# A change to a kernel

A Trainium2 kernel in raw Bass. Each change is traced through the code before it is run; then its result is given, and at the end why.

## The inputs

The reference program's inputs, by name, type and shape:

~~~text
L0_attn_hidden_states: float32 [8, 1024, 256]
L0_attn_cos: float32 [256, 16]
L0_attn_sin: float32 [256, 16]
L0_attn_wq: float32 [256, 256]
L0_attn_bq: float32 [256]
L0_attn_wk: float32 [256, 256]
L0_attn_wv: float32 [256, 256]
L0_attn_bv: float32 [256]
L0_attn_wo: float32 [256, 256]
L0_attn_bo: float32 [256]
L0_ffn_gate_w: float32 [16, 256]
L0_ffn_Wg: float32 [16, 512, 256]
L0_ffn_Wu: float32 [16, 512, 256]
L0_ffn_Wd: float32 [16, 256, 512]
L0_ffn_Ws_g: float32 [512, 256]
L0_ffn_Ws_u: float32 [512, 256]
L0_ffn_Ws_d: float32 [256, 512]
~~~

## The kernel

This version passes the check below. Parts that the changes do not touch are left out, as marked.

~~~python
import concourse.bass as bass
from concourse import mybir
from contextlib import ExitStack
F32 = mybir.dt.float32
BF16 = mybir.dt.bfloat16
FR = mybir.dt.float32r
I32 = mybir.dt.int32
U32 = mybir.dt.uint32
ALU = mybir.AluOpType
ACT = mybir.ActivationFunctionType
AX = mybir.AxisListType
P = 128
QUAD = 32
EPS = 1e-5
NEWTON_STEPS = 3
RSQRT_MAGIC = float(0x5F3759DF)
D, F, E = 256, 512, 16
class Tally:
    def __init__(self, sem, base=0):
        self.sem, self.base, self.n = sem, base, 0
    def inc(self, instruction):
        instruction.then_inc(self.sem, 1)
        self.n += 1
    def wait(self, engine):
        engine.wait_ge(self.sem, self.base + self.n)
def rsqrt_step(nc, k, y, tmp, half, var):
    if k == 0:
        return nc.vector.tensor_scalar(tmp, var, EPS, None, ALU.add)
    if k == 1:
        nc.vector.tensor_scalar(half, tmp, -0.5, None, ALU.mult)
        return nc.vector.tensor_scalar(y.bitcast(I32), tmp.bitcast(I32), 1, None, ALU.logical_shift_right)
    if k == 2:
        return nc.vector.tensor_scalar(y.bitcast(I32), y.bitcast(I32), -1.0, RSQRT_MAGIC, ALU.mult, ALU.add)
    if k % 3 == 0:
        return nc.vector.tensor_tensor(tmp, y, y, ALU.mult)
    if k % 3 == 1:
        return nc.vector.tensor_tensor(tmp, tmp, half, ALU.mult)
    return nc.vector.scalar_tensor_tensor(y, tmp, 1.5, y, ALU.add, ALU.mult)
RSQRT_STEPS = 3 + 3 * NEWTON_STEPS
def three(nc, out, hi, lo, stationary, moving, first, last):
    a_hi, a_lo = hi[0][stationary], lo[0][stationary]
    b_hi, b_lo = hi[1][moving], lo[1][moving]
    nc.tensor.matmul(out, a_hi, b_hi, start=first, stop=False)
    nc.tensor.matmul(out, a_hi, b_lo, start=False, stop=False)
    return nc.tensor.matmul(out, a_lo, b_hi, start=False, stop=last)
def attention(nc, d, ident, SC, B):
    H, NH, HD = 256, 16, 16
    T = 1024
    TT = T // P
    G = NH // 4
    KH = H // P
    STEPS = G * 2 * TT
    UNITS = 2 * G
    LEAD, LAG = 12, 2
    ROPE_TILES = 2
    ROT = 4
    RING = 3
    P_STEPS = 3
    LAST = B * STEPS
    CHECKS = 32 * UNITS * B
    TILES = (6, 7, 0, 1, 2, 3, 4, 5)
    BESIDE = {0: (-1, "aot", 0, 0), 1: (-1, "aot", 1, 0), 3: (0, "v", 7),
# ... lines 63 to 74 left out
    FIRST = {61: (1, "v", 0), 52: (1, "v", 1), 53: (1, "v", 2), 55: (1, "v", 3),
             58: (1, "v", 4), 59: (1, "v", 5), 60: (1, "v", 6), }
    def beside(V):
        b, S = V // STEPS, V % STEPS
        out = []
        if V >= 11 and S % 8 == 3:
            unit = (V - 11) // 8
            out.append(("ot", unit // UNITS, unit % UNITS))
        table = BESIDE if V >= 0 else FIRST
        if S in table:
            more, kind, *rest = table[S]
            if 0 <= b + more < B:
                out.append((kind, b + more, *rest))
        return out
    HEAD = ([("xt", 0, h, half) for half in range(2) for h in range(KH)]
            + [(n, 0, i) for i in TILES for n in ("q", "k")]
            + [("bo",)])
    TAIL = ([("ot", B - 1, UNITS - 1)] + [("aot", B - 1, h, half) for half in range(2) for h in range(KH)]
            + [("proj", B - 1, i) for i in range(TT)] + [("x2t", B - 1, h, half) for half in range(2) for h in range(KH)]
            + [("lg", B - 1, n) for n in range(4)])
    ORDER = HEAD + [item for V in range(-LEAD, LAST)
                    for item in ([("ex", V, j) for j in range(4)] if V >= 0 else []) + beside(V)] + TAIL
    PLACE = {item: n for n, item in enumerate(ORDER)}
    assert len(PLACE) == len(ORDER)
    def done(item):
        return PLACE[item] + 1
    def check(m):
        unit, n = m // 32, m % 32
        return unit, (2, 3, 0, 1)[n % 4], n // 4 % 2, 4 * (unit % 2) + n // 8
    ctx = ExitStack()
    with ctx:
        def sb(name, shape, dt):
            return ctx.enter_context(nc.sbuf_tensor("sb_" + name, shape, dt))
        def sem(name):
            return ctx.enter_context(nc.semaphore(name))
        WH = sb("WH", [P, KH, 4 * H], FR)
        WL = sb("WL", [P, KH, 4 * H], FR)
# ... lines 112 to 116 left out
        QS = [sb(f"QS{n}", [P, H], F32) for n in range(2)]
# ... lines 118 to 120 left out
        XA = sb("XA", [P, TT, H], F32)
        XR = sb("XR", [P, TT, H], F32)
        XN2 = sb("XN2", [P, TT, H], F32)
        XH = sb("XH", [P, KH, T], FR)
        XL = sb("XL", [P, KH, T], FR)
        XT = sb("XT", [P, KH, T], F32)
        AH = sb("AH", [P, KH, T], FR)
        AL = sb("AL", [P, KH, T], FR)
        QP = [sb(f"QP{n}", [P, G, TT, 4, QUAD], BF16) for n in range(2)]
        KP = sb("KP", [P, G, TT, 4, QUAD], BF16)
        QT = [sb(f"QT{g}", [P, T], BF16) for g in range(G)]
        KT = [sb(f"KT{g}", [P, T], BF16) for g in range(G)]
        VA = [sb(f"VA{n}", [P, TT, NH, QUAD], F32) for n in range(2)]
        PR = [sb(f"PR{n}", [P, 4, 512], F32) for n in range(P_STEPS)]
        OT = sb("OT", [P, 512], F32)
        AR = sb("AR", [P, 16, HD + 1], F32)
        AO = sb("AO", [P, TT, H], F32)
        W_raw = AO[:].rearrange("p a c -> p (a c)").rearrange("p (k n) -> p k n", k=KH)
        PJ = [sb(f"PJ{n}", [P, H], F32) for n in range(4)]
        LG = sb("LG", [P, TT, E], F32)
        MX = sb("MX", [P, 2, 2, 4, 4], F32)
        rest = sb("rest", [P, 4, 4], F32)
        RD = sb("RD", [P, 16], F32)
        stats = sb("stats", [P, TT, 6], F32)
        mv = [sb(f"mv{n}", [P, TT, 2], F32) for n in range(2)]
        rstd = [sb(f"rstd{n}", [P, TT], F32) for n in range(2)]
        nt1 = sb("nt1", [P, TT], F32)
        nt2 = sb("nt2", [P, TT], F32)
        minus_half = sb("minus_half", [P, TT], F32)
        spread = sb("spread", [P, TT], F32)
        refine = sb("refine", [P, TT], F32)
# ... lines 152 to 158 left out
        ring = [ctx.enter_context(nc.psum_tensor(f"ring{i}", [P, 512], F32)) for i in range(RING)]
        rot = [ctx.enter_context(nc.psum_tensor(f"rot{i}", [P, 512], F32)) for i in range(ROT)]
        pv_bank = ctx.enter_context(nc.psum_tensor("pv", [P, 512], F32))
# ... lines 162 to 170 left out
        wl_ready = sem("wl_ready")
        const_ready = sem("const_ready")
        fills = sem("fills")
        bias_ready = sem("bias_ready")
        bo_ready = sem("bo_ready")
        rstd_ready = [sem(f"rstd_ready{n}") for n in range(2)]
        mv_ready = [sem(f"mv_ready{n}") for n in range(2)]
        xn_ready = [sem(f"xn_ready{h}") for h in range(2)]
        xn2_ready = [sem(f"xn2_ready{h}") for h in range(2)]
        xs_ready = sem("xs_ready")
        as_ready = sem("as_ready")
        x1_ready = sem("x1_ready")
        rope_done = sem("rope_done")
# ... lines 184 to 199 left out
        pool_own = sem("pool_own")
        N_CONST = 7
        block = ctx.enter_context(nc.Block())
        @block.sync
        def _(sp):
            def rows(name, b):
                return d[name][bass.ds(b * T, T), :].rearrange("(i p) h -> p i h", p=P)
            sp.dma_start(XA[:], rows("x", 0)).then_inc(xa_in, 16)
            sp.dma_start(ident[:], d["ident"]).then_inc(ident_in, 16)
            for n, name in enumerate(("wq", "wk", "wv", "wo")):
# ... lines 210 to 217 left out
            def load_next(b):
                sp.wait_ge(rot_done, done(("xt", b - 1, 1, 1)))
                sp.dma_start(XA[:], rows("x", b)).then_inc(xa_in, 16)
            def store_x1(b):
                sp.wait_ge(x1_ready, TT * (b + 1))
                sp.dma_start(rows("out", b), XR[:]).then_inc(x1_out, 16)
            def store_xn2(b):
                for h in range(2):
                    sp.wait_ge(xn2_ready[h], 2 * (b + 1))
                sp.dma_start(rows("xn2", b), XN2[:]).then_inc(xn2_out, 16)
            def store_turned(b):
                sp.wait_ge(rot_done, done(("x2t", b, KH - 1, 1)))
                sp.dma_start(d["xn2T"][bass.ds(b * H, H), :].rearrange("(k p) t -> p k t", p=P), XT[:]).then_inc(xt2_out, 16)
            def turn_heads(b, g):
                sp.wait_ge(rope_done, 2 * ROPE_TILES * (b + 1))
                sp.wait_ge(q_biased, TT * (b + 1))
                sp.wait_ge(rot_done, done(("k", b, 5)))
                if b:
                    sp.wait_ge(rot_full, done(("ex", STEPS * (b - 1) + 16 * g + 15, 3)))
                for A, out in ((QP[b % 2], QT[g]), (KP, KT[g])):
                    sp.dma_start_transpose(out[:].rearrange("p (m t) -> p m t", t=P),
                                           A[:, g].rearrange("p t j c -> p (t j c)")).then_inc(qk_turned[g], 16)
            def turn_maxima(unit):
                b, g, qh = unit // UNITS, unit % UNITS // 2, unit % 2
                sp.wait_ge(parts_ready, unit + 1)
                sp.dma_start_transpose(QT[g][:, 512 * qh:512 * qh + 512].rearrange("p (m t) -> p m t", t=P),
                                       QP[b % 2][:, g, 4 * qh:4 * qh + 4].rearrange("p t j c -> p (t j c)")
                                       ).then_inc(q2_turned[unit % 2], 16)
            sp.dma_start(XR[:], rows("x", 0)).then_inc(xr_in, 16)
            load_next(1)
            for g in range(G):
                turn_heads(0, g)
            turn_maxima(0)
            for b in range(B):
# ... lines 252 to 263 left out
                if b:
                    store_xn2(b - 1)
                    sp.wait_ge(x1_out, 16 * b)
                    sp.wait_ge(xn2_out, 16 * b)
                    sp.dma_start(XR[:], rows("x", b)).then_inc(xr_in, 16)
                turn_maxima(n + 6)
                if b < B - 1:
# ... lines 271 to 284 left out
        def _(pool):
            own = Tally(pool_own)
            own.inc(nc.gpsimd.memset(minus_half[:], -0.5))
            for n in range(2):
                own.inc(nc.gpsimd.memset(VA[n][:], 0.0))
                own.wait(pool)
                nc.gpsimd.memset(VA[n][:, :, :, HD:HD + 1], 1.0).then_inc(fills, 1)
            def rope(b):
                pool.wait_ge(rot_done, done(("k", b, 7)))
                pool.wait_ge(q_biased, TT * b + 2)
                for n, A in enumerate((QP[b % 2], KP)):
# ... lines 296 to 298 left out
                    def over(c, t, lo, hi):
                        return c[:, t, lo:hi].unsqueeze(1).unsqueeze(1).to_broadcast([P, G, 4, hi - lo])
                    for t in range(ROPE_TILES):
# ... lines 302 to 304 left out
                        own.inc(nc.gpsimd.tensor_tensor(rt2[:, t, :, :, h:HD], a[:, :, :, 0:h], over(sinb, t, h, HD), ALU.mult))
                    own.wait(pool)
                    for t in range(ROPE_TILES):
                        a = A[:, :, TT - ROPE_TILES + t, :, 0:HD]
                        nc.gpsimd.tensor_tensor(a, rt1[:, t], rt2[:, t], ALU.add).then_inc(rope_done, 1)
            def clear_maxima(b):
                own.inc(nc.gpsimd.memset(QP[b % 2][:].rearrange("p g t j c -> p (g t j) c")[:, :, HD:HD + 3], 0.0))
                own.wait(pool)
            def split_maxima(unit):
                b, g, qh = unit // UNITS, unit % UNITS // 2, unit % 2
# ... lines 315 to 317 left out
                own.inc(nc.gpsimd.tensor_copy(to[0], whole))
                own.wait(pool)
                own.inc(nc.gpsimd.tensor_tensor(rest[:], whole, to[0], ALU.subtract))
                own.wait(pool)
                own.inc(nc.gpsimd.tensor_copy(to[1], rest[:]))
                own.wait(pool)
                own.inc(nc.gpsimd.tensor_tensor(rest[:], rest[:], to[1], ALU.subtract))
                own.wait(pool)
                nc.gpsimd.tensor_copy(to[2], rest[:]).then_inc(parts_ready, 1)
            def split(item, hi, lo, ready):
                _, b, h, half = item
                c = slice(512 * half, 512 * half + 512)
                pool.wait_ge(rot_done, done(item))
                own.inc(nc.gpsimd.tensor_copy(hi[:, h, c], XT[:, h, c]))
                own.wait(pool)
                nc.gpsimd.tensor_tensor(lo[:, h, c], XT[:, h, c], hi[:, h, c].bitcast(F32), ALU.subtract).then_inc(ready, 1)
            def bias_q(b, i):
                pool.wait_ge(rot_done, done(("q", b, i)))
                n = TILES.index(i)
                out = QP[b % 2][:, :, i, :, 0:HD]
                nc.gpsimd.tensor_tensor(out, QS[n % 2][:].rearrange("p (g j c) -> p g j c", j=4, c=HD),
                                        b_q[:].rearrange("p (g j c) -> p g j c", j=4, c=HD), ALU.add).then_inc(q_biased, 1)
            def add_projection(b, i):
                pool.wait_ge(rot_done, done(("proj", b, i)))
                pool.wait_ge(bias_ready, TT // 2 * (b + 1))
                nc.gpsimd.tensor_tensor(XR[:, i, :], XR[:, i, :], PJ[i % 4][:], ALU.add).then_inc(x1_ready, 1)
            def add_bias(b, n):
                pool.wait_ge(xr_in, 16 * (b + 1))
                x = XR[:, 2 * n:2 * n + 2, :]
                nc.gpsimd.tensor_tensor(x, x, b_o[:].unsqueeze(1).to_broadcast([P, 2, H]), ALU.add).then_inc(bias_ready, 1)
            def inverse_root(n, count):
                y = rstd[n]
                pool.wait_ge(mv_ready[n], count)
                own.inc(nc.gpsimd.tensor_scalar(spread[:], mv[n][:, :, 1], EPS, None, ALU.add))
                own.wait(pool)
                own.inc(nc.gpsimd.tensor_tensor(y[:], spread[:], minus_half[:], ALU.pow))
                own.wait(pool)
                own.inc(nc.gpsimd.tensor_tensor(refine[:], y[:], y[:], ALU.mult))
                own.wait(pool)
                own.inc(nc.gpsimd.tensor_tensor(refine[:], refine[:], spread[:], ALU.mult))
                own.wait(pool)
                own.inc(nc.gpsimd.tensor_scalar(refine[:], refine[:], -0.5, 1.5, ALU.mult, ALU.add))
                own.wait(pool)
                nc.gpsimd.tensor_tensor(y[:], y[:], refine[:], ALU.mult).then_inc(rstd_ready[n], 1)
            def normalise(n, b, out, src, ready, quarter):
                pool.wait_ge(rstd_ready[n], b)
                i = slice(2 * quarter, 2 * quarter + 2)
                shape = [P, 2, H]
                own.inc(nc.gpsimd.tensor_tensor(out[:, i, :], src[:, i, :], mv[n][:, i, 0:1].to_broadcast(shape),
                                                ALU.subtract))
                own.wait(pool)
                nc.gpsimd.tensor_tensor(out[:, i, :], out[:, i, :], rstd[n][:, i].unsqueeze(2).to_broadcast(shape),
                                        ALU.mult).then_inc(ready[quarter // 2], 1)
            def scale(unit):
                b, g, qh = unit // UNITS, unit % UNITS // 2, unit % 2
                pool.wait_ge(recip_ready, unit + 1)
                nc.gpsimd.tensor_tensor(
                    AO[:, 4 * qh:4 * qh + 4, 64 * g:64 * g + 64].rearrange("p t (j c) -> p t j c", c=HD),
                    AR[:, :, 0:HD].rearrange("p (t j) c -> p t j c", j=4),
                    RD[:].rearrange("p (t j) -> p t j", j=4).unsqueeze(3).to_broadcast([P, 4, 4, HD]),
                    ALU.mult).then_inc(ao_ready, 1)
            pool.wait_ge(ident_in, 16)
            pool.wait_ge(const_in, 16 * N_CONST)
# ... lines 381 to 385 left out
            pool.wait_ge(rot_done, done(("bo",)))
            nc.gpsimd.tensor_tensor(b_o[:], b_o[:], PJ[0][:], ALU.add).then_inc(bo_ready, 1)
            pool.wait_ge(bo_ready, 1)
            for n in range(TT // 2):
                add_bias(0, n)
            split_maxima(0)
            for V in range(LAST):
# ... lines 393 to 404 left out
                        split(item, XH, XL, xs_ready)
                    elif item[0] == "q":
                        bias_q(b + 1, item[2])
                if more and b and S == 10:
                    clear_maxima(b + 1)
                if more and S == 7:
                    inverse_root(0, b + 1)
                if b and S == 27:
                    inverse_root(1, b)
                if more and 13 <= S <= 16:
                    normalise(0, b + 2, XA, XA, xn_ready, S - 13)
                if more and S == 29:
                    rope(b + 1)
# ... lines 418 to 423 left out
        def _(dve):
            own = Tally(dve_own)
            for A in (*QP, KP):
                own.inc(nc.vector.memset(A[:], 0.0))
            own.wait(dve)
            own.inc(nc.vector.memset(KP[:].rearrange("p g t j c -> p (g t j) c")[:, :, HD:HD + 3], -1.0))
            def gather_stats(src, tiles):
                for i in tiles:
                    own.inc(nc.vector.bn_stats(stats[:, i, :], src[:, i, :]))
            def merge_stats(n, tiles, last=False):
                own.wait(dve)
                for i in tiles:
                    step = nc.vector.bn_aggr(mv[n][:, i, :], stats[:, i, :])
                    if last and i == tiles[-1]:
                        step.then_inc(mv_ready[n], 1)
                    else:
                        own.inc(step)
            def newton(n, k):
                own.wait(dve)
                step = rsqrt_step(nc, k, rstd[n][:], nt1[:], nt2[:], mv[n][:, :, 1])
                if k == RSQRT_STEPS - 1:
                    step.then_inc(rstd_ready[n], 1)
                else:
                    own.inc(step)
            def normalise(n, b, out, src, ready):
                dve.wait_ge(rstd_ready[n], b)
                for i in range(TT):
                    step = nc.vector.tensor_scalar(out[:, i, :], src[:, i, :], mv[n][:, i, 0:1], rstd[n][:, i:i + 1],
                                                   ALU.subtract, ALU.mult)
                    if i % 2:
                        step.then_inc(ready[i // (TT // 2)], 1)
            def split(item, hi, lo, ready):
                _, b, h, half = item
                c = slice(512 * half, 512 * half + 512)
                dve.wait_ge(rot_done, done(item))
                own.inc(nc.vector.tensor_copy(hi[:, h, c], XT[:, h, c]))
                own.wait(dve)
                nc.vector.tensor_tensor(lo[:, h, c], XT[:, h, c], hi[:, h, c].bitcast(F32), ALU.subtract).then_inc(ready, 1)
            def maximum(m):
                unit, j, half, qt = check(m)
                dve.wait_ge(ring_full, m + 1)
                nc.vector.reduce_max(MX[:, unit % 2, half, j, qt % 4:qt % 4 + 1], ring[m % RING][:], AX.X
                                     ).then_inc(ring_done, 1)
            def join_halves(unit):
                dve.wait_ge(ring_done, 32 * (unit + 1))
                nc.vector.tensor_tensor(MX[:, unit % 2, 0], MX[:, unit % 2, 0], MX[:, unit % 2, 1],
                                        ALU.max).then_inc(maxima_ready, 1)
            def weighted(unit):
                dve.wait_ge(rot_done, done(("ot", unit // UNITS, unit % UNITS)))
                nc.vector.reciprocal(RD[:], AR[:, :, HD]).then_inc(recip_ready, 1)
            def shift_logits(b):
                dve.wait_ge(rot_done, done(("lg", b, 3)))
                own.inc(nc.vector.reduce_max(top[:], LG[:], AX.X))
                own.wait(dve)
                nc.vector.tensor_tensor(shifted[:], LG[:], top[:].unsqueeze(2).to_broadcast([P, TT, E]),
                                        ALU.subtract).then_inc(shifted_ready, 1)
            def finish_gates(b):
                dve.wait_ge(powers_ready, b + 1)
                own.inc(nc.vector.reduce_sum(total[:], powers[:], AX.X))
                own.wait(dve)
                own.inc(nc.vector.reciprocal(total[:], total[:]))
                own.wait(dve)
                own.inc(nc.vector.tensor_tensor(SC[:, :, b * E:b * E + E], powers[:],
                                                total[:].unsqueeze(2).to_broadcast([P, TT, E]), ALU.mult))
            dve.wait_ge(xa_in, 16)
            gather_stats(XA, range(TT))
            merge_stats(0, range(TT))
            for k in range(RSQRT_STEPS):
                newton(0, k)
            normalise(0, 1, XA, XA, xn_ready)
            dve.wait_ge(ident_in, 16)
            dve.wait_ge(const_in, 16 * N_CONST)
            nc.vector.tensor_copy(cosb[:], cs_in[:, 0])
            nc.vector.tensor_copy(bv[:], bv_in[:].unsqueeze(2).to_broadcast([P, KH, P]))
            own.inc(nc.vector.tensor_copy(sinb[:], cs_in[:, 1]))
            own.wait(dve)
            nc.vector.tensor_scalar(sinb[:, :, 0:HD // 2], sinb[:, :, 0:HD // 2], -1.0, None,
                                    ALU.mult).then_inc(const_ready, 1)
            dve.wait_ge(wh_ready, 1)
            nc.vector.tensor_tensor(WL[:], W_raw[:], WH[:].bitcast(F32), ALU.subtract).then_inc(wl_ready, 1)
            for item in HEAD[:4]:
                split(item, XH, XL, xs_ready)
            for V in range(-LEAD, LAST):
# ... lines 507 to 516 left out
                    maximum(m + 3)
                    if m % 32 == 28:
                        join_halves(m // 32)
                if more and S <= 3:
                    if S == 0:
                        dve.wait_ge(xa_in, 16 * (b + 2))
                    gather_stats(XA, (2 * S, 2 * S + 1))
                if more and S == 4:
                    for h in range(2):
                        dve.wait_ge(xn_ready[h], 2 * (b + 1))
                if more and S in (4, 5):
                    merge_stats(0, range(4 * (S - 4), 4 * (S - 3)), S == 5)
                if prev and 21 <= S <= 24:
                    dve.wait_ge(x1_ready, TT * (b - 1) + 2 * (S - 20))
                    gather_stats(XR, (2 * (S - 21), 2 * (S - 21) + 1))
                if prev and S == 25:
                    for h in range(2):
                        dve.wait_ge(xn2_ready[h], 2 * (b - 1))
                    merge_stats(1, range(TT), True)
                if prev and S == 52:
                    shift_logits(b - 1)
                if prev and S == 55:
                    finish_gates(b - 1)
            for unit in range((LAST - 13) // 8 + 1, UNITS * B):
                weighted(unit)
            for item in TAIL[1:5]:
                split(item, AH, AL, as_ready)
            for i in range(TT):
                dve.wait_ge(bias_ready, TT // 2 * B)
                dve.wait_ge(rot_done, done(("proj", B - 1, i)))
                nc.vector.tensor_tensor(XR[:, i, :], XR[:, i, :], PJ[i % 4][:], ALU.add).then_inc(x1_ready, 1)
            for h in range(2):
                dve.wait_ge(xn2_ready[h], 2 * (B - 1))
            for i in range(4):
                dve.wait_ge(x1_ready, TT * (B - 1) + 2 * i + 2)
                gather_stats(XR, (2 * i, 2 * i + 1))
            merge_stats(1, range(TT))
            for k in range(RSQRT_STEPS):
                newton(1, k)
            dve.wait_ge(xn2_out, 16 * (B - 1))
            normalise(1, B, XN2, XR, xn2_ready)
            shift_logits(B - 1)
            finish_gates(B - 1)
        @block.scalar
        def _(act):
            act.wait_ge(w_in, 64)
            nc.scalar.copy(WH[:], W_raw[:]).then_inc(wh_ready, 1)
            def empty(item):
                n = PLACE[item]
                R = rot[n % ROT]
# ... lines 567 to 607 left out
                elif kind == "proj":
                    _, b, i = item
                    if TT * b + i >= 4:
                        act.wait_ge(x1_ready, TT * b + i - 3)
                    elif i == 0:
                        act.wait_ge(bo_ready, 1)
# ... lines 614 to 620 left out
            def evacuate(unit):
                act.wait_ge(pv_done, 8 * (unit + 1))
                nc.scalar.copy(OT[:], pv_bank[:]).then_inc(ot_ready, 1)
            def gate_powers(b):
                act.wait_ge(shifted_ready, b + 1)
                nc.scalar.activation(powers[:], shifted[:], ACT.Exp).then_inc(powers_ready, 1)
# ... lines 627 to 645 left out
        def _(pe):
            pe.wait_ge(ident_in, 16)
            def bank(item):
                n = PLACE[item]
                if n >= ROT:
                    pe.wait_ge(rot_done, n - ROT + 1)
                return rot[n % ROT]
            def turned(R, src, h, half):
                for m in range(4):
                    out = nc.tensor.transpose(R[:, P * m:P * m + P], src[:, 4 * half + m, P * h:P * h + P], ident[:])
                return out
            def fill(item):
                R = bank(item)
                kind = item[0]
                if kind == "xt":
                    _, b, h, half = item
                    pe.wait_ge(xn_ready[half], 2 * (b + 1))
                    out = turned(R, XA, h, half)
                elif kind == "aot":
                    _, b, h, half = item
                    pe.wait_ge(ao_ready, UNITS * b + UNITS - 1 + half)
                    out = turned(R, AO, h, half)
                elif kind == "x2t":
                    _, b, h, half = item
                    pe.wait_ge(xn2_ready[half], 2 * (b + 1))
                    out = turned(R, XN2, h, half)
                elif kind in ("q", "k", "v"):
# ... lines 673 to 703 left out
            def head(j):
                return slice(QUAD * j, QUAD * j + QUAD)
            def score_rows(m):
                unit, j, half, qt = check(m)
                b, g = unit // UNITS, unit % UNITS // 2
                if m % 64 == 0:
                    pe.wait_ge(qk_turned[g], 32 * (b + 1))
                if m >= RING:
                    pe.wait_ge(ring_done, m - RING + 1)
                r = head(j)
                nc.tensor.matmul(ring[m % RING][:], QT[g][r, P * qt:P * qt + P], KT[g][r, 512 * half:512 * half + 512],
                                 start=True, stop=True, tile_position=(r.start, 0)).then_inc(ring_full, 1)
            def score_turned(V, j):
                unit = V // 8
                b, g, qh, kt = unit // UNITS, unit % UNITS // 2, unit % 2, V % 8
                if kt == 0 and j == 0:
                    pe.wait_ge(q2_turned[unit % 2], 16 * (unit // 2 + 1))
                R = bank(("ex", V, j))
                r = head(j)
                nc.tensor.matmul(R[:], KT[g][r, P * kt:P * kt + P], QT[g][r, 512 * qh:512 * qh + 512], start=True, stop=True,
                                 tile_position=(r.start, 0)).then_inc(rot_full, 1)
            def weigh_values(V):
                unit, kt = V // 8, V % 8
                b, g = unit // UNITS, unit % UNITS // 2
                if kt == 0 and unit:
                    pe.wait_ge(ot_ready, unit)
                pe.wait_ge(rot_done, done(("ex", V, 3)))
                for j in range(4):
                    out = nc.tensor.matmul(pv_bank[head(j), :], VA[b % 2][:, kt, 4 * g + j, :], PR[V % P_STEPS][:, j, :],
                                           start=(kt == 0), stop=(kt == TT - 1))
                out.then_inc(pv_done, 1)
# ... lines 735 to 758 left out
KD, KF = D // P, F // P
CAP = 128
def feed_forward(nc, d, ident, SC, WT, IX, W, WH, WL, shared_out, B, shared):
    T = 1024
    TT = T // P
    BE = B * E
    CT = 4 if shared else B // 2
    N = CT * P
    HALVES = 2
    K = HALVES if shared else 2 * HALVES
    R = B if shared else E // 2
    ROUNDS = CAP // 8
    SHARED_STORES = 16 * B * HALVES // 2
    tag = "sh_" if shared else "ex_"
    ctx = ExitStack()
    with ctx:
        def sb(name, shape, dt):
            return ctx.enter_context(nc.sbuf_tensor(tag + name, shape, dt))
        def sem(name):
            return ctx.enter_context(nc.semaphore(tag + name))
        XG = [sb(f"XG{c}", [P, KD, N] if shared else [P, CT, D], F32) for c in range(2)]
        XH = [sb(f"XH{c}", [P, KD, N], FR) for c in range(2)]
        XL = [sb(f"XL{c}", [P, KD, N], FR) for c in range(2)]
        GL = [sb(f"GL{c}", [P, N], F32) for c in range(2)]
        HF = [sb(f"HF{c}", [P, N], F32) for c in range(2)]
        HH = [sb(f"HH{c}", [P, KF, N], FR) for c in range(2)]
        HL = [sb(f"HL{c}", [P, KF, N], FR) for c in range(2)]
        YS = [sb(f"YS{c}", [P, CT, D], F32) for c in range(2)]
# ... lines 787 to 796 left out
        else:
            rows_in = sb("rows_in", [P, B], U32)
            rows_out = sb("rows_out", [P, B], U32)
            WC = [sb(f"WC{q}", [P, B], F32) for q in range(2)]
            pool_scratch = sb("pool_scratch", [P, 1], F32)
        gu = [ctx.enter_context(nc.psum_tensor(f"{tag}gu{i}", [P, 2, 512], F32)) for i in range(2)]
        turned = ctx.enter_context(nc.psum_tensor(f"{tag}turned", [P, KD, 512], F32))
        y = ctx.enter_context(nc.psum_tensor(f"{tag}y", [P, 2, 512], F32))
# ... lines 805 to 829 left out
        own_sem = sem("own")
        block = ctx.enter_context(nc.Block())
        def groups(engine, body):
            body(0, True, R == 1)
            if R > 2:
                with engine.Fori(1, R - 1) as r:
                    body(r, False, False)
            if R > 1:
                body(R - 1, False, True)
        Y_INC = CT if not shared else 1
        X_INC = 16 if shared else 16 * CT
        def expert(r, k):
            return 2 * r + k // HALVES
        def weights_at(e):
            if e is None:
                return [d["SgT"], d["SuT"], d["SdT"]]
            return [d["WgT"][bass.ds(e * D, D), :], d["WuT"][bass.ds(e * D, D), :], d["WdT"][bass.ds(e * F, F), :]]
        def load_weights(sp, e):
            for i, src in enumerate(weights_at(e)):
                sp.dma_start(W[i][:], src.rearrange("(k p) n -> p k n", p=P)).then_inc(w_in[i], 16)
        def turn_of(e):
            if shared:
                return 0 if e is None else 1
            return e - 1
        @block.sync
        def _(sp):
            if shared:
                def rows(name, n):
                    return d[name][bass.ds(n * N, N), :].rearrange("(i p) h -> p i h", p=P)
                def load(r, k):
                    n = r * K + k
                    if not (isinstance(n, int) and n < 2):
                        sp.wait_ge(xl_ready, n - 1)
                    sp.dma_start(XG[k % 2][:], d["xn2T"][bass.ds(r * D, D), N * k:N * k + N].rearrange("(k p) t -> p k t", p=P)
                                 ).then_inc(x_in[k % 2], 16)
                def load_x1(r, k):
                    n = r * K + k
                    if not (isinstance(n, int) and n < 2):
                        sp.wait_ge(ys_ready, n - 1)
                    sp.dma_start(X1[k % 2][:], rows("out", n)).then_inc(x1_in[k % 2], 16)
                def store(r, k):
                    n = r * K + k
                    sp.wait_ge(ys_ready, n + 1)
                    sp.dma_start(rows("out", n), YS[k % 2][:]).then_inc(y_out[k % 2], 16)
# ... lines 874 to 879 left out
                load_weights(sp, 0)
                def group(r, first, last):
                    for k in range(K):
                        if not (last and k >= K - 2):
                            load(r if k < K - 2 else r + 1, (k + 2) % K)
                        if not (first and k == 0):
                            store(r if k else r - 1, (k - 1) % K)
                        if not (last and k == K - 1):
                            load_x1(r if k < K - 1 else r + 1, (k + 1) % K)
# ... lines 889 to 892 left out
                def load_next(e):
                    if not (isinstance(e, int) and e == 0):
                        sp.wait_ge(wl_ready, 3 * (turn_of(e) + 1))
                    load_weights(sp, e + 1)
# ... lines 897 to 903 left out
        def _(pool):
            if shared:
                return
            def settle(own):
                if not isinstance(own.base, int) or own.base + own.n > 0:
                    own.wait(pool)
                own.inc(nc.gpsimd.tensor_tensor(pool_scratch[:], ident[:, 0:1], ident[:, 0:1], ALU.mult))
            def take_rows(IC, e, own, taken):
                settle(own)
                nc.gpsimd.tensor_copy(IC[:], IX[:, :, bass.ds(e, 1)].rearrange("p b a -> p (b a)")
                                      ).then_inc(taken, 1)
                pool.wait_ge(taken, e + 1)
# ... lines 916 to 930 left out
            def scatter(r, k, own):
# ... lines 932 to 945 left out
                for t in range(CT):
                    b = CT * (k % HALVES) + t
                    nc.gpsimd.indirect_dma_start(
                        out=d["out"], out_offset=bass.IndirectOffsetOnAxis(ap=rows_out[:, b:b + 1], axis=0),
                        in_=YS[k % 2][:, t, :], in_offset=None, compute_op=ALU.add).then_inc(y_out[k % 2], 16)
            own = Tally(settled)
            gather(0, 0, own)
            gather(0, 1, own)
            HEAD = own.n
            PER = 2 * K + 2 * (K // HALVES)
            def group(r, first, last):
                own = Tally(settled, HEAD if first else HEAD + r * PER - 1)
                for k in range(K):
                    if not (last and k >= K - 2):
                        gather(r if k < K - 2 else r + 1, (k + 2) % K, own)
                    if not (first and k == 0):
                        scatter(r if k else r - 1, (k - 1) % K, own)
# ... lines 963 to 968 left out
        def _(act):
            def split_weights(e, q, i):
                act.wait_ge(w_in[i], 16 * (turn_of(e) + 1))
                nc.scalar.copy(WH[q][i][:], W[i][:]).then_inc(wh_ready, 1)
            def split_tokens(r, k):
                n = r * K + k
                if shared:
                    act.wait_ge(x_in[k % 2], 16 * (r + 1))
                    if not (isinstance(n, int) and n < 2):
                        act.wait_ge(gu_full, KF * (n - 1))
                    nc.scalar.copy(XH[k % 2][:], XG[k % 2][:]).then_inc(xh_ready, 1)
                else:
                    act.wait_ge(turned_full, n + 1)
                    nc.scalar.copy(XH[k % 2][:], turned[:, :, 0:N]).then_inc(xh_ready, 1)
            def gelu(n, f):
                act.wait_ge(gu_full, KF * n + f + 1)
                nc.scalar.activation(GL[f % 2][:], gu[f % 2][:, 0, 0:N], ACT.Gelu).then_inc(gelu_ready, 1)
            def high(n, k, f):
                act.wait_ge(hf_ready, KF * n + f + 1)
                nc.scalar.copy(HH[k % 2][:, f, :], HF[f % 2][:]).then_inc(hh_ready, 1)
# ... lines 989 to 992 left out
            if shared:
                split_weights(None, 1, 2)
            def group(r, first, last):
                for k in range(K):
                    n = r * K + k
# ... lines 998 to 1023 left out
        def _(dve):
            def split_weights(e, q, i):
                dve.wait_ge(wh_ready, 3 * turn_of(e) + i + 1)
                nc.vector.tensor_tensor(WL[q][i][:], W[i][:], WH[q][i][:].bitcast(F32),
                                        ALU.subtract).then_inc(wl_ready, 1)
            def take_scores(e, q):
                if not (isinstance(e, int) and e < 2):
                    dve.wait_ge(ys_ready, Y_INC * HALVES * (e - 1))
                nc.vector.tensor_copy(WC[q][:], WT[:, :, bass.ds(e, 1)].rearrange("p b a -> p (b a)")
                                      ).then_inc(wc_ready, 1)
            def split_tokens(r, k):
                n = r * K + k
                dve.wait_ge(xh_ready, n + 1)
                nc.vector.tensor_tensor(XL[k % 2][:], XG[k % 2][:] if shared else turned[:, :, 0:N],
                                        XH[k % 2][:].bitcast(F32), ALU.subtract).then_inc(xl_ready, 1)
            def product(n, f):
                i = KF * n + f
                if not (isinstance(i, int) and i < 2):
                    dve.wait_ge(hl_ready, i - 1)
                dve.wait_ge(gelu_ready, i + 1)
                nc.vector.tensor_tensor(HF[f % 2][:], GL[f % 2][:], gu[f % 2][:, 1, 0:N], ALU.mult).then_inc(hf_ready, 1)
            def low(n, k, f):
                dve.wait_ge(hh_ready, KF * n + f + 1)
                nc.vector.tensor_tensor(HL[k % 2][:, f, :], HF[f % 2][:], HH[k % 2][:, f, :].bitcast(F32),
                                        ALU.subtract).then_inc(hl_ready, 1)
            def result(r, k):
# ... lines 1050 to 1057 left out
                if shared:
                    dve.wait_ge(x1_in[k % 2], 16 * (r * (K // 2) + k // 2 + 1))
                    nc.vector.tensor_tensor(YS[k % 2][:], yv, X1[k % 2][:], ALU.add).then_inc(ys_ready, 1)
                else:
                    dve.wait_ge(wc_ready, expert(r, k) + 1)
                    for t in range(CT):
                        b = CT * (k % HALVES) + t
                        nc.vector.tensor_scalar(YS[k % 2][:, t, :], yv[:, t, :], WC[(k // HALVES) % 2][:, b:b + 1],
                                                None, ALU.mult).then_inc(ys_ready, 1)
            CHUNKS = R * K
            TURNS = -(-ROUNDS // CHUNKS)
            def select(s, part, own):
                own.wait(dve)
                if part == 0:
                    nc.vector.memset(dve_scratch[:], 0.0)
                    own.inc(nc.vector.max(v8[:], sct[:]))
                elif part == 1:
                    nc.vector.tensor_copy(vals[:, bass.ds(8 * s, 8)], v8[:])
                    own.inc(nc.vector.max_index(i8[:], v8[:], sct[:]))
                else:
                    nc.vector.tensor_copy(inds[:, bass.ds(8 * s, 8)], i8[:])
                    own.inc(nc.vector.match_replace(sct[:], v8[:], sct[:], -1.0))
# ... lines 1080 to 1085 left out
            if shared:
# ... lines 1087 to 1089 left out
                dve.wait_ge(sct_ready, 1)
            def group(r, first, last):
                own = Tally(own_sem, 3 * TURNS * K * r)
                for k in range(K):
# ... lines 1094 to 1125 left out
            if shared:
                assert TURNS * CHUNKS == ROUNDS
                own = Tally(own_sem, 3 * ROUNDS)
                own.wait(dve)
                own.inc(nc.vector.tensor_copy(indf[:], inds[:]))
                own.wait(dve)
# ... lines 1132 to 1142 left out
            def turn_tokens(r, k):
                n = r * K + k
                pe.wait_ge(x_in[k % 2], X_INC * (r * (K // 2) + k // 2 + 1))
                if not (isinstance(n, int) and n == 0):
                    pe.wait_ge(xl_ready, n)
                for c in range(KD):
                    for t in range(CT):
                        out = nc.tensor.transpose(turned[:, c, P * t:P * t + P], XG[k % 2][:, t, P * c:P * c + P], ident[:])
                out.then_inc(turned_full, 1)
            def up(n, k, q, f):
                i = KF * n + f
                if not (isinstance(i, int) and i < 2):
                    pe.wait_ge(hf_ready, i - 1)
                for m in range(2):
                    for c in range(KD):
                        out = three(nc, gu[f % 2][:, m, 0:N], (WH[q][m], XH[k % 2]), (WL[q][m], XL[k % 2]),
                                    (slice(None), c, slice(P * f, P * f + P)), (slice(None), c, slice(None)),
                                    c == 0, c == KD - 1)
                out.then_inc(gu_full, 1)
            def weight_set(k):
                return 1 if shared else k // HALVES % 2
            def need_weights(r, k, i):
                if shared and isinstance(r, int) and r == 0 and k == 0:
                    pe.wait_ge(wl_ready, i)
                if not shared and not (isinstance(r, int) and expert(r, k) == 0):
                    pe.wait_ge(wl_ready, 3 * turn_of(expert(r, k)) + i)
# ... lines 1169 to 1210 left out
def program(nc, d, B):
    d["xn2T"] = nc.dram_tensor("xn2T", (B * D, 1024), F32, kind="Internal").ap()
    with ExitStack() as ctx:
        SC = ctx.enter_context(nc.sbuf_tensor("gate_scores", [P, 1024 // P, B * E], F32))
        WT = ctx.enter_context(nc.sbuf_tensor("taken_scores", [P, B, E], F32))
        IX = ctx.enter_context(nc.sbuf_tensor("taken_rows", [P, B, E], U32))
        ident = ctx.enter_context(nc.sbuf_tensor("identity", [P, P], F32))
        attention(nc, d, ident, SC, B)
        shapes = [[P, KD, F], [P, KD, F], [P, KF, D]]
        W = [ctx.enter_context(nc.sbuf_tensor(f"weights{i}", shape, F32)) for i, shape in enumerate(shapes)]
        WH, WL = [[[ctx.enter_context(nc.sbuf_tensor(f"weights_{part}{q}{i}", shape, FR)) for i, shape in enumerate(shapes)]
                   for q in range(2)] for part in ("high", "low")]
        shared_out = [ctx.enter_context(nc.semaphore(f"shared_out{c}")) for c in range(2)]
        feed_forward(nc, d, ident, SC, WT, IX, W, WH, WL, shared_out, B, True)
        feed_forward(nc, d, ident, SC, WT, IX, W, WH, WL, shared_out, B, False)
def kernel(**inputs):
# ... lines 1227 to 1230 left out
    B, T, H = a["hidden_states"].shape
# ... lines 1232 to 1243 left out
    d = {n: nc.dram_tensor(n, v.shape, mybir.dt.from_np(v.dtype), kind="ExternalInput").ap() for n, v in arrays.items()}
    d["xn2"] = nc.dram_tensor("xn2", (B * T, H), F32, kind="Internal").ap()
    d["out"] = nc.dram_tensor("out", (B * T, H), F32, kind="ExternalOutput").ap()
# ... lines 1247 to 1250 left out
~~~

## The check

Each version is built for the chip and then run in the instruction-level simulator with its race detector on. The run must end, and the outputs must be finite and agree with the reference within bounds. A version can fail by a data race, a semaphore race, a deadlock, NaN or inf, wrong values, a read of memory that it has not written, or a refusal by the build. The simulator fills memory that was never written with NaN and refuses most reads of bytes that still belong to an earlier tile. The race detector takes semaphore waits and drains, with what follows from them, as order. Queue order serves between TensorE's matmuls and transposes, except in the row-tile case below; on another engine it does not order a compute instruction's write after an earlier compute instruction's read, whatever the distance. It also counts as data races, when nothing orders them, two engines on one PSUM bank and 32-partition quadrant, reads included; two matmuls from different row tiles of one tiling mode into one bank and quadrant; and two Pool instructions in which different Q7 cores both read or both write the same 16 partitions, the cores being counted from each operand's start partition. A wait on an engine's compute instruction covers its earlier compute instructions. Most reads of SBUF or PSUM bytes last written under another tensor's name are refused, padding included.

## Change 1, to the kernel above

~~~diff
--- before.py
+++ after.py
@@ -23,9 +23,9 @@
         self.n += 1
     def wait(self, engine):
         engine.wait_ge(self.sem, self.base + self.n)
-def rsqrt_step(nc, k, y, tmp, half, var):
+def rsqrt_step(nc, k, y, tmp, half, squares):
     if k == 0:
-        return nc.vector.tensor_scalar(tmp, var, EPS, None, ALU.add)
+        return nc.vector.tensor_scalar(tmp, squares, 1.0 / D, EPS, ALU.mult, ALU.add)
     if k == 1:
         nc.vector.tensor_scalar(half, tmp, -0.5, None, ALU.mult)
         return nc.vector.tensor_scalar(y.bitcast(I32), tmp.bitcast(I32), 1, None, ALU.logical_shift_right)
@@ -141,8 +141,9 @@
         MX = sb("MX", [P, 2, 2, 4, 4], F32)
         rest = sb("rest", [P, 4, 4], F32)
         RD = sb("RD", [P, 16], F32)
-        stats = sb("stats", [P, TT, 6], F32)
-        mv = [sb(f"mv{n}", [P, TT, 2], F32) for n in range(2)]
+        stats = [sb(f"stats{n}", [P, TT // 2, 6], F32) for n in range(2)]
+        mean = [s[:].rearrange("p a (b n) -> p (a b) n", n=3)[:, :, 1:2] for s in stats]
+        squares = [s[:].rearrange("p a (b n) -> p (a b) n", n=3)[:, :, 2] for s in stats]
         rstd = [sb(f"rstd{n}", [P, TT], F32) for n in range(2)]
         nt1 = sb("nt1", [P, TT], F32)
         nt2 = sb("nt2", [P, TT], F32)
@@ -174,7 +175,7 @@
         bias_ready = sem("bias_ready")
         bo_ready = sem("bo_ready")
         rstd_ready = [sem(f"rstd_ready{n}") for n in range(2)]
-        mv_ready = [sem(f"mv_ready{n}") for n in range(2)]
+        stats_ready = [sem(f"stats_ready{n}") for n in range(2)]
         xn_ready = [sem(f"xn_ready{h}") for h in range(2)]
         xn2_ready = [sem(f"xn2_ready{h}") for h in range(2)]
         xs_ready = sem("xs_ready")
@@ -347,8 +348,8 @@
                 nc.gpsimd.tensor_tensor(x, x, b_o[:].unsqueeze(1).to_broadcast([P, 2, H]), ALU.add).then_inc(bias_ready, 1)
             def inverse_root(n, count):
                 y = rstd[n]
-                pool.wait_ge(mv_ready[n], count)
-                own.inc(nc.gpsimd.tensor_scalar(spread[:], mv[n][:, :, 1], EPS, None, ALU.add))
+                pool.wait_ge(stats_ready[n], TT // 2 * count)
+                own.inc(nc.gpsimd.tensor_scalar(spread[:], squares[n], 1.0 / H, EPS, ALU.mult, ALU.add))
                 own.wait(pool)
                 own.inc(nc.gpsimd.tensor_tensor(y[:], spread[:], minus_half[:], ALU.pow))
                 own.wait(pool)
@@ -363,7 +364,7 @@
                 pool.wait_ge(rstd_ready[n], b)
                 i = slice(2 * quarter, 2 * quarter + 2)
                 shape = [P, 2, H]
-                own.inc(nc.gpsimd.tensor_tensor(out[:, i, :], src[:, i, :], mv[n][:, i, 0:1].to_broadcast(shape),
+                own.inc(nc.gpsimd.tensor_tensor(out[:, i, :], src[:, i, :], mean[n][:, i].to_broadcast(shape),
                                                 ALU.subtract))
                 own.wait(pool)
                 nc.gpsimd.tensor_tensor(out[:, i, :], out[:, i, :], rstd[n][:, i].unsqueeze(2).to_broadcast(shape),
@@ -427,20 +428,12 @@
                 own.inc(nc.vector.memset(A[:], 0.0))
             own.wait(dve)
             own.inc(nc.vector.memset(KP[:].rearrange("p g t j c -> p (g t j) c")[:, :, HD:HD + 3], -1.0))
-            def gather_stats(src, tiles):
-                for i in tiles:
-                    own.inc(nc.vector.bn_stats(stats[:, i, :], src[:, i, :]))
-            def merge_stats(n, tiles, last=False):
-                own.wait(dve)
-                for i in tiles:
-                    step = nc.vector.bn_aggr(mv[n][:, i, :], stats[:, i, :])
-                    if last and i == tiles[-1]:
-                        step.then_inc(mv_ready[n], 1)
-                    else:
-                        own.inc(step)
+            def gather_stats(n, src, pair):
+                nc.vector.bn_stats(stats[n][:, pair, :], src[:, 2 * pair:2 * pair + 2, :].rearrange("p a c -> p c a")
+                                   ).then_inc(stats_ready[n], 1)
             def newton(n, k):
                 own.wait(dve)
-                step = rsqrt_step(nc, k, rstd[n][:], nt1[:], nt2[:], mv[n][:, :, 1])
+                step = rsqrt_step(nc, k, rstd[n][:], nt1[:], nt2[:], squares[n])
                 if k == RSQRT_STEPS - 1:
                     step.then_inc(rstd_ready[n], 1)
                 else:
@@ -448,7 +441,7 @@
             def normalise(n, b, out, src, ready):
                 dve.wait_ge(rstd_ready[n], b)
                 for i in range(TT):
-                    step = nc.vector.tensor_scalar(out[:, i, :], src[:, i, :], mv[n][:, i, 0:1], rstd[n][:, i:i + 1],
+                    step = nc.vector.tensor_scalar(out[:, i, :], src[:, i, :], mean[n][:, i], rstd[n][:, i:i + 1],
                                                    ALU.subtract, ALU.mult)
                     if i % 2:
                         step.then_inc(ready[i // (TT // 2)], 1)
@@ -486,8 +479,9 @@
                 own.inc(nc.vector.tensor_tensor(SC[:, :, b * E:b * E + E], powers[:],
                                                 total[:].unsqueeze(2).to_broadcast([P, TT, E]), ALU.mult))
             dve.wait_ge(xa_in, 16)
-            gather_stats(XA, range(TT))
-            merge_stats(0, range(TT))
+            for pair in range(TT // 2):
+                gather_stats(0, XA, pair)
+            dve.wait_ge(stats_ready[0], TT // 2)
             for k in range(RSQRT_STEPS):
                 newton(0, k)
             normalise(0, 1, XA, XA, xn_ready)
@@ -520,19 +514,15 @@
                 if more and S <= 3:
                     if S == 0:
                         dve.wait_ge(xa_in, 16 * (b + 2))
-                    gather_stats(XA, (2 * S, 2 * S + 1))
-                if more and S == 4:
-                    for h in range(2):
-                        dve.wait_ge(xn_ready[h], 2 * (b + 1))
-                if more and S in (4, 5):
-                    merge_stats(0, range(4 * (S - 4), 4 * (S - 3)), S == 5)
+                        for h in range(2):
+                            dve.wait_ge(xn_ready[h], 2 * (b + 1))
+                    gather_stats(0, XA, S)
                 if prev and 21 <= S <= 24:
+                    if S == 21 and b > 1:
+                        for h in range(2):
+                            dve.wait_ge(xn2_ready[h], 2 * (b - 1))
                     dve.wait_ge(x1_ready, TT * (b - 1) + 2 * (S - 20))
-                    gather_stats(XR, (2 * (S - 21), 2 * (S - 21) + 1))
-                if prev and S == 25:
-                    for h in range(2):
-                        dve.wait_ge(xn2_ready[h], 2 * (b - 1))
-                    merge_stats(1, range(TT), True)
+                    gather_stats(1, XR, S - 21)
                 if prev and S == 52:
                     shift_logits(b - 1)
                 if prev and S == 55:
@@ -547,10 +537,10 @@
                 nc.vector.tensor_tensor(XR[:, i, :], XR[:, i, :], PJ[i % 4][:], ALU.add).then_inc(x1_ready, 1)
             for h in range(2):
                 dve.wait_ge(xn2_ready[h], 2 * (B - 1))
-            for i in range(4):
-                dve.wait_ge(x1_ready, TT * (B - 1) + 2 * i + 2)
-                gather_stats(XR, (2 * i, 2 * i + 1))
-            merge_stats(1, range(TT))
+            for pair in range(TT // 2):
+                dve.wait_ge(x1_ready, TT * (B - 1) + 2 * pair + 2)
+                gather_stats(1, XR, pair)
+            dve.wait_ge(stats_ready[1], TT // 2 * B)
             for k in range(RSQRT_STEPS):
                 newton(1, k)
             dve.wait_ge(xn2_out, 16 * (B - 1))
~~~

### Trace

1. The hunks in order.
- `rsqrt_step`: step 0 becomes `squares * (1.0 / D) + EPS`, with D = 256 = H. Touches `nt1`.
- Allocation: `stats` becomes two tensors [P, 4, 6]; `mv` is removed. `mean[n]` is a view [P, 8, 1] and `squares[n]` a strided view [P, 8].
- `mv_ready` is renamed `stats_ready`.
- Pool `inverse_root`: waits `stats_ready[n] >= 4 * count` and reads `squares[n]`.
- Pool `normalise`: reads `mean[n][:, i]`.
- DVE: `merge_stats` is removed. `gather_stats` is one `bn_stats` per tile pair on a "p c a" view and increments `stats_ready[n]`. `newton` reads `squares[n]`.
- DVE `normalise`: the scalar is `mean[n][:, i]`.
- Prologue: four gathers, then `stats_ready[0] >= 4`.
- Loop: the `xn_ready` waits move to S == 0; the `xn2_ready` waits move to S == 21 under `b > 1`.
- Tail: four gathers, then `stats_ready[1] >= 4 * B`.

2. Do the views pick the right values? The input `src[:, 2p:2p+2, :]` as "p c a" has shape [P, 256, 2] and streams 512 elements, with tile 2p at even positions and tile 2p+1 at odd positions. The view "p a (b n) -> p (a b) n" with n = 3 maps tile t = 2a + b to column 6a + 3b + n. Tile 0 has its mean at column 1 and squares at 2, tile 1 at 4 and 5, tile 7 at 22 and 23 of 24. The merge is uniform, since a steps 6 and b steps 3 with two values of b. The arithmetic is right if the six outputs are (count, mean, count × variance) for even elements and then for odd ones: squares / 256 + EPS is then variance + EPS. The Trainium skill does not say what `bn_stats` writes, nor whether it takes a 3-D input. The six-column width in the code fits two triples; this stays the open point.

3. Are the new operands legal? All are fp32 in SBUF and start at partition 0. In DVE `normalise`, `mean[n][:, i]` with integer i is [P, 1], fp32 like `rstd[n][:, i:i + 1]`. The Trainium skill, "VectorE: DVE Perf Modes", requires two [P, 1] scalars of one instruction to share a dtype, and they do. In Pool `normalise` the slice gives [P, 2, 1], broadcast to [P, 2, 256]. `squares[n]` [P, 8] matches `spread` and `nt1`. Space: 96 bytes × 2 replace 192 + 128 bytes, so it shrinks.

4. Prologue on DVE. Four `bn_stats` take `stats_ready[0]` to 4. The removed `merge_stats` carried the `own.wait(dve)` that stood between `bn_stats` and its reader. Now `dve.wait_ge(stats_ready[0], TT // 2)` stands before `newton(0, 0)` reads `squares[0]` and before `normalise(0, 1, XA, XA, xn_ready)` overwrites XA. All 24 columns of `stats0` are written under that name before the first read. The `Tally` counts adjust by themselves, since `own.n` is counted at trace time.

5. Counts of `stats_ready[0]`. The prologue gives 4. Loop batch b adds 4 at S = 0..3, for a total of 4(b + 2). Pool calls `inverse_root(0, b + 1)` at S == 7, and that line is not in the diff. It waits for 4(b + 1). In the passing code the prologue's `merge_stats(0, range(TT))` had `last=False` and never incremented `mv_ready[0]`, so b + 1 meant the loop's merge of batch b. Now the prologue does increment. The count b + 1 therefore falls one round short.
- b = 0: waits for 4, met by the prologue; the new gathers give 5..8.
- b = 1: waits for 8, met by batch 0's gathers; the needed value is 12.
- Last trip, b = B − 2: waits for 4(B − 1); the needed value is 4B.

6. Does another line order the read `tensor_scalar(spread[:], squares[n], ...)` after the gathers at S = 0..3 of the same batch? Pool's printed waits up to S == 7 are `rot_done`, `bo_ready`, `xr_in` and the like. `rot_done` follows ACT and PE, which in turn follow DVE through `ring_done` and `recip_ready`. An order would need a DVE increment issued after `gather_stats(0, XA, 3)`. `weighted(unit)` and `maximum` at S ≥ 4 would be such increments. Pool's `scale` waits on `recip_ready`, and `split_maxima` presumably follows `maxima_ready` from `join_halves`. Where these calls fall is in lines 393 to 404, 315 to 317 and 507 to 516, which are left out.

7. What can be placed from printed lines? The tail loop starts at `(LAST - 13) // 8 + 1`, which points to `weighted(unit)` at V = 8·unit + 13. With the "ot" item at V = 8·unit + 11, the calls land at S = 13 in batch 0 and at S ≡ 5 mod 8 afterwards. In batch 0 no `scale` can come before S == 7, since "ot" of unit 0 is at V = 11. The checks total 32·8 = 256 per batch over 64 steps, four per step starting at V = −12. So m = 4(V + 12), and `m % 32 == 28` falls at V = −5, 3, 11. `join_halves(1)` is issued at V = 3, before that step's gather in the printed order (`maximum(m + 3)`, `join_halves`, then `gather_stats`). A Pool wait on that `maxima_ready` covers pairs 0..2 at most. Pair 3 is written after it, and the next join is at V = 11, past S == 7. A longer chain through `ring_done`, PE, `rot_done` and a Pool `rot_done` wait at S = 5..7 cannot be excluded from the printed lines, because the `BESIDE` table is mostly left out. Its visible part puts next-batch "xt" and "q" items after `normalise` at S = 13..16, and previous-batch items do not exist at b = 0. In batch 0 no printed line orders DVE's write of `stats0[:, 3, :]` with Pool's read of `squares[0]`.

8. Is a semaphore race met instead? A wait for 4 is always passed by the fourth increment of one in-order DVE stream, so the increment that meets it is unambiguous. The fault lies in the data access: Pool reads `stats0` while or before DVE rewrites it. If it were merely early, `rstd[0]` would come from batch 0's statistics and the values would be wrong, but the detector meets the unordered pair first.

9. Counts of `stats_ready[1]`. There is no prologue round. Batch b ≥ 1 adds 4 at S = 21..24, total 4b, and `inverse_root(1, b)` waits for 4b, which matches. The tail adds 4 to 4(B − 1), and the wait is `TT // 2 * B`, which matches too. Rewriting `stats1` follows `xn2_ready[h] >= 2(b − 1)`, posted after Pool's last read of `mean[1]`. For b = 1 no earlier reader exists.

10. Rewriting `stats0` at S == 0: `xn_ready[h] >= 2(b + 1)` follows the normalise of batch b, DVE's own for b = 0 (last increment on i = 7) and Pool's afterwards. That closes the write after the reads of `mean[0]`.

11. Weighing. The count in `inverse_root(0, b + 1)` is one round short on every schedule, from batch 0. The semantics and legality of the interleaved `bn_stats` are unsettled but possible only. An unseen wait chain could hide the race, which would give a pass. The forecast is a data race on `stats0` between DVE's `bn_stats` and Pool's `tensor_scalar` in `inverse_root`.

Verdict before the run: it fails with a data race (chance of passing: 17 in 100).

### Result

The version failed with a data race.

~~~text
RaceCondition: Single-core race (core 0)
READ(sb_stats0) without proper synchronization with prior op WRITE(sb_stats0) which is DVE instruction #112, but this READ is only synchronized with DVE instructions through #111.
Prior Instruction I-2625 : DVE BNStats out=[dt.float32@sb_stats0_set+18:[[24, 128], [1, 6]]] in=[dt.float32@sb_XA_set+1536:[[2048, 128], [1, 256], [256, 2]]]  update:S[stats_ready0]++1
Current Instruction I-557 :  PL TensorScalarPtr wait:S[stats_ready0]>=4 out=[dt.float32@sb_spread_set:[[8, 128], [1, 8]]] in=[dt.float32@sb_stats0_set+2:[[24, 128], [3, 8]], 0.00390625, 0.00001] op0=AluOpType.mult reverse0=False op1=AluOpType.add reverse1=False apply_transpose=False is_tensor_scalar_addr=False is_scalar_tensor_tensor=False is_tensor_tensor_scan=False negate_second_output=False  update:S[pool_own]++1
~~~

## Trying a fix

Step 5 found this fault. The message's `stats_ready0>=4` is `4 * count` with count 1 in `inverse_root(0, b + 1)`. The unsynchronized write, at offset 18, is pair 3. Since the prologue now increments too, count must be `b + 2`. The `stats_ready[1]` waits need no change.

~~~diff
--- before.py
+++ after.py
@@ -410,5 +410,5 @@
                     clear_maxima(b + 1)
                 if more and S == 7:
-                    inverse_root(0, b + 1)
+                    inverse_root(0, b + 2)
                 if b and S == 27:
                     inverse_root(1, b)
~~~

The wait becomes 8 in batch 0 and 4(b + 2) later, so it covers all four gathers of the same batch. Those are issued at S = 0..3 and need no Pool work from S == 7 on, so a deadlock is unlikely, and no space is added. The next rewrite of `stats0` stays behind `xn_ready`. The remaining risk is that the first run stopped before any output was compared, so the six columns of the interleaved `bn_stats` could still give wrong values. Chance of passing: 87 in 100.

The patched version passed the check.

The run confirms the count: with `b + 2` the race is gone, no second fault shows, and the outputs agree with the reference, which ends the forecast's doubt about the six columns in the simulator. The patched version was not run on a chip. The patch cures the fault: Pool now waits for the gathers whose results it reads. It gives up no part of the change, and the printed lines show no other place to mend.

## Why change 1 failed

The rule comes from the code and the check: a read on another engine than the write must be ordered after it, by a wait whose count takes in an increment on the write or on a later compute instruction of its engine, or by a longer chain of waits and drains. After the change neither orders batch 0's read after pair 3's write. Before the change the prologue's `merge_stats(0, range(TT))` kept `last=False` and never incremented `mv_ready[0]`, so `b + 1` named the merge of the loop's batch b.

A chip is exposed too: the Trainium skill, "Trainium Architecture — The Big Picture", says that engines synchronize only through semaphores, so tiles 6 and 7 could take the previous batch's variance (not run).

The trace in hindsight. The forecast was right, by the real cause. Step 5 decided it. Step 7 singled out pair 3, as the message does; its placing of `join_halves` and `weighted` rested on left-out lines, and "through #111" agrees with it without naming the wait.

Step 3's space count holds: 192 bytes replace 320. Step 7 is false where it says that the visible part of `BESIDE` puts next-batch "xt" and "q" items after `normalise`. The printed entries are two previous-batch "aot" items at S = 0 and 1 and a same-batch "v" item at S = 3. The printed line that holds "xt" behind `normalise` is the `xn_ready` wait in `fill`. The short count of step 5 does not depend on this.

Settled: no unseen chain in steps 6 and 7 hides the race. The patched version keeps the interleaved `bn_stats` and passes, so step 2's layout and 3-D input hold in the simulator, which settles nothing about the chip.

To carry over. When a change moves a semaphore's increment to another instruction, recount its total at every wait, call sites outside the diff included, and check whether a prologue that was silent before now increments it.
